# A change to a kernel

A Trainium2 kernel in raw Bass. Each change is traced through the code before it is run; then its result is given, and at the end why.

## The inputs

From the reference program:

~~~python
kernel_name = 'mk_recurrent_d2_jaxref_r8_f7e1cc'
~~~

The reference program's inputs, by name, type and shape:

~~~text
L0_attn_x: float32 [4, 256, 256]
L0_attn_Wq: float32 [256, 256]
L0_attn_Wk: float32 [256, 256]
L0_attn_Wv: float32 [256, 256]
L0_attn_Wo: float32 [256, 256]
L0_ffn_router_weight: float32 [16, 256]
L0_ffn_router_bias: float32 [16]
L0_ffn_gate_up_proj: float32 [16, 256, 512]
L0_ffn_gate_up_proj_bias: float32 [16, 512]
L0_ffn_down_proj: float32 [16, 256, 256]
L0_ffn_down_proj_bias: float32 [16, 256]
L1_attn_Wqk: float32 [256, 256]
L1_attn_bqk: float32 [256]
L1_attn_Wv: float32 [256, 256]
L1_attn_bv: float32 [256]
L1_attn_Wu: float32 [256, 256]
L1_attn_bu: float32 [256]
L1_attn_Wo: float32 [256, 256]
L1_attn_bo: float32 [256]
L1_attn_ln_g: float32 [256]
L1_attn_ln_b: float32 [256]
L1_ffn_router_w: float32 [256, 32]
L1_ffn_w_gate: float32 [32, 256, 96]
L1_ffn_w_up: float32 [32, 256, 96]
L1_ffn_w_down: float32 [32, 96, 256]
L1_ffn_ws_gate: float32 [256, 512]
L1_ffn_ws_up: float32 [256, 512]
L1_ffn_ws_down: float32 [512, 256]
~~~

## The kernel

This version passes the check below. Parts that the changes do not touch are left out, as marked.

~~~python
import concourse.bass as bass
from concourse import mybir
from contextlib import ExitStack
P = 128
D = 256
KD = D // P
TOK = 1024
NTT = TOK // P
TOPK = 4
HEADS, DH = 16, 16
BATCH, SEQ = 4, 256
HALF = 8
# ... lines 13 to 16 left out
LIMIT, ALPHA = 7.0, 1.702
EPS = 1e-5
PARTS = 2.0 ** 15
HALF_ROWS = P // 2
# ... lines 21 to 23 left out
NT0, NT1 = tiles_needed(E0, P), tiles_needed(E1, HALF_ROWS)
C_ID, C_IOTA, C_TOK, C_MASK, C_TRI, C_BD, C_PMOD, C_PART, C_HALF, C_END = (0, 128, 256, 264, 520, 648, 776, 777, 778, 779)
# ... lines 26 to 39 left out
    for w, scale in ((0, -np.float32(DH) ** -0.5), (1, np.float32(1.0))):
# ... lines 41 to 46 left out
def build_program(nc, x, consts, wqkv0, wo0, wr0, rb0, gub0, dnb0, gu0, dn0,
# ... lines 48 to 51 left out
    with ctx:
        def sb(name, shape, dt=f32):
            return ctx.enter_context(nc.sbuf_tensor(name, shape, dt))
# ... lines 55 to 57 left out
        ys_dram = [nc.dram_tensor(f"sorted_rows{n}", (nt * P, D), f32, kind="Internal").ap()
                   for n, nt in ((0, NT0), (1, NT1))]
        cst = sb("cst", [P, C_END])
        ident = cst[:, C_ID:C_ID + P]
# ... lines 62 to 67 left out
        maskz = cst[:, C_MASK:C_MASK + 2 * P]
# ... lines 69 to 72 left out
        ones_e = sb("ones_e", [P, E1])
        big = sb("experts", [P, E0 * KD * 2 * F0 + E0 * KD * D])
# ... lines 75 to 96 left out
        att = sb("att", [P, 8192])
        til = sb("til", [P, 5120])
# ... lines 99 to 102 left out
        heads_qk = [big[:, at:at + 4096].rearrange("p (w q t) -> p w q t", w=2, q=4) for at in (4096, 8192)]
# ... lines 104 to 111 left out
        xg = til[:, 0:1024].rearrange("p (s n) -> p s n", s=4)
        xgT = til[:, 1024:1536].rearrange("p (s k t) -> p s k t", s=2, k=KD)
        gbuf = til[:, 1536:2048].rearrange("p (s n) -> p s n", s=2)
        ubuf = til[:, 2048:2560].rearrange("p (s n) -> p s n", s=2)
        sig = til[:, 2560:3072].rearrange("p (s n) -> p s n", s=2)
        hT = til[:, 3584:4096].rearrange("p (s k t) -> p s k t", s=2, k=KD)
        ybuf = til[:, 4096:5120].rearrange("p (s n) -> p s n", s=4)
        xgT1 = til[:, 1024:2048].rearrange("p (s c k t) -> p s c k t", s=2, c=2, k=KD)
        rows_h = til[:, 2048:2560].rearrange("p (s c n) -> p s c n", s=2, c=2)
        sig1 = til[:, 2560:3072].rearrange("p (s c n) -> p s c n", s=2, c=2)
        hT1 = til[0:F1, 3584:4096].rearrange("p (s c t) -> p s c t", s=2, c=2)
        xn_free = xn[:, :, :].rearrange("p t n -> p (t n)")
        gu_second = [xn_free[:, n * 384:(n + 1) * 384] for n in range(4)]
# ... lines 125 to 131 stand in the diff
        shs = til[:, 2048:3072].rearrange("p (s t) -> p s t", s=2)
        a1T = til[:, 3072:3584].rearrange("p (s k t) -> p s k t", s=2, k=KD)
        fbuf = til[:, 3584:4096].rearrange("p (s n) -> p s n", s=2)
        fsig = til[:, 512:1536].rearrange("p (s n) -> p s n", s=4)
        rou = sb("rou", [P, 3584])
        ohs = [a.bitcast(bf16) for a in (big[:, 15360:15616], rou[:, 0:512])]
        sl4 = rou[:, 512:1536]
        amat = rou[:, 1536:3584].bitcast(fp16).rearrange("p (i h n j) -> p i h n j", i=NTT, h=2, j=2)
# ... lines 140 to 182 left out
        wtile = sb("wtile", [P, NT1])
        stk = sb("stk", [P, 2, 2, SEQ])
        ost = stk[:, 0, :, 0:P]
        wbs = [a.bitcast(fp16)
# ... lines 187 to 192 stand in the diff
        ps = ctx.enter_context(nc.psum_tensor("ps", [P, 8, 512], f32))
        psf = ps[:, :, :].rearrange("p b n -> p (b n)")
# ... lines 195 to 207 left out
        class Layer:
            def __init__(self, n):
# ... lines 210 to 224 left out
                self.wexp_out = sem(f"top_exps{n}")
# ... lines 226 to 230 left out
                self.lists = sem(f"lists_owners_weights{n}")
                self.xg_full = [sem(f"gathered{n}_{j}") for j in range(4)]
                self.xgT_done = sem(f"gathered_turned{n}")
                self.xgT_ready = sem(f"xgT_ready{n}")
# ... lines 235 to 257 left out
        L = [Layer(0), Layer(1)]
# ... lines 259 to 286 left out
        def run_tiles(s, stages):
            def slot4(work):
                return lambda t, j: work(t, t % 4)
            run_steps(s.NT, 4, [(lag, every, slot4(work)) for lag, every, work in stages])
# ... lines 291 to 295 left out
        def run_pairs(stages):
            run_steps(BATCH * HEADS // 2, BATCH * HEADS // 2, stages)
# ... lines 298 to 303 left out
        MIXED = (("up", 0), ("up", 1), ("keys", 0), ("up", 2), ("keys", 1), ("queries", 0), ("up", 3), ("keys", 2),
                 ("queries", 1), ("up", 4), ("keys", 3), ("queries", 2), ("up", 5), ("queries", 3))
        def place_head(eng, half, n):
            q, r, f = n // 8, n // 2 % 4, n % 2
            head = HALF * (4 * q + r)
# ... lines 309 to 314 stand in the diff
        def _(sp):
            x_rows = x.rearrange("(t p) d -> p t d", p=P)
# ... lines 317 to 341 left out
            def tile_weight(t):
                if t == 0:
                    sp.wait_ge(L[0].lists, 2)
# ... lines 345 to 350 left out
            def store_tiles(s):
                rows = ys_dram[s.n].rearrange("(t p) d -> t p d", p=P)
                def store(t, j):
                    sp.wait_ge(s.y_ready, t + 1)
                    sp.dma_start(rows[t], ybuf[:, j, :]).then_inc(s.y_stored[j], 16)
                def place_heads(half, k):
                    if k == 0:
                        sp.wait_ge(s_rope, NTT // 2 * (half + 1))
# ... lines 359 to 408 left out
        def _(po):
# ... lines 410 to 446 left out
            def rotate(i):
                at = slice(i % 2 * P, (i % 2 + 1) * P)
# ... lines 449 to 498 left out
        def _(ac):
# ... lines 500 to 502 left out
            def turned(s, i):
                ac.wait_ge(s.xT_done, i + 1)
                ac.activation(s.xnT[:, :, i * P:(i + 1) * P],
                              ps[:, i % 2, 0:D].rearrange("p (k t) -> p k t", k=KD), ACT.Copy).then_inc(s.xnT_ready, 1)
            def narrow(s, i):
                ac.wait_ge(s.nar_done, i + 1)
                to = v_rows[:, i, :] if s.n == 0 else u1r[:, i, :]
                ac.activation(to, ps[:, narrow_bank(s, i), 0:D], ACT.Copy).then_inc(s.nar_read, 1)
            def wide(s, i):
                ac.wait_ge(s.wide_done, i + 1)
                if s.n == 0:
                    ac.activation(qkT[:, i // 4, i % 4 // 2, i % 2, :], ps[:, 4 + i % 4, :], ACT.Copy).then_inc(s.wide_read, 1)
# ... lines 515 to 517 left out
            def top_exp(s):
                ac.wait_ge(s.lg_read, NTT // 2 + 1)
                ac.activation(wraw[:, :, :], wraw[:, :, :], ACT.Exp).then_inc(s.wexp_out, 1)
            def turn_and_project(s):
# ... lines 522 to 541 left out
                for upto in columns:
                    for i in upto:
                        ac.wait_ge(s.eq_ready, i + 1)
                        ac.activation(bmat[:, i, :, 0:s.NT, :], eqt[:, i, :, 0:s.NT, :], ACT.Copy, scale=tokid[:, i:i + 1]).then_inc(s.b_ready, 1)
                    if copied == s.n + 1 and s.n == 1:
                        top_exp(s)
                    wide(s, copied)
# ... lines 549 to 555 stand in the diff
                if i % 4 == 0:
                    ac.wait_ge(s_vst, (2, 8)[i // 4])
                ac.activation(vst[:, i, :, 0:DH], v_rows[:, i, :].rearrange("p (h d) -> p h d", d=DH), ACT.Copy).then_inc(s_vst, 1)
            def tiles(s):
                def turn(t, j):
# ... lines 561 to 567 stand in the diff
                    if p >= 2:
                        ac.wait_ge(s.gu_done, 2 * p - 2)
                    ac.activation(xgT1[:, p % 2, :, :, :], ps[:, p % 2, :].rearrange("p (c k t) -> p c k t", c=2, k=KD), ACT.Copy)\
# ... lines 571 to 577 stand in the diff
                    if p >= 2:
                        ac.wait_ge(s.h_ready, p - 1)
                    ac.activation(sig1[:, p % 2, :, 0:F1], ps[:, 2 + p % 2, 0:4 * F1].rearrange("p (c n) -> p c n", c=2)[:, :, 0:F1], ACT.Silu)\
                      .then_inc(s.sig_ready, 1)
                def copy_down(p):
                    t = 2 * p + 1
                    if p == 0:
                        ac.wait_ge(s_w1, 256)
                        ac.wait_ge(s.lists, 2)
                        ac.wait_ge(s_wo, BATCH)
# ... lines 588 to 594 left out
                    ac.activation(dn_second[t % 4], dn1_sb[:, bass.ds(e * D, D)], ACT.Copy).then_inc(s.dn_copied_act, 1)
                def weigh_two(p):
                    for t in (2 * p, 2 * p + 1):
                        weigh(t, t % 4)
                def weigh(t, j):
                    ac.wait_ge(s.y_done, t + 1 if s.n == 0 else t // 2 * 2 + 2)
                    if t >= 4:
# ... lines 602 to 614 stand in the diff
                        if k == 0:
                            ac.wait_ge(s_rope, NTT // 2 * (half + 1))
                        if 3 * k + 2 < 32:
                            place_head(ac, half, 3 * k + 2)
                def bias_rows(t, j):
                    if t == 14:
                        ac.wait_ge(s.rank_done, 4 + NTT)
                        ac.activation(wt_turned, ps[:, 4, :].bitcast(bf16), ACT.Copy).then_inc(s.wexp_out, 1)
                    if t in (17, 19, 21, 23):
                        b = (t - 17) // 2
                        ac.wait_ge(s.rank_done, 5 + NTT + b)
                        ac.activation(fsum2[:, 2 * b:2 * b + 2, :], ps[:, 5 - b % 2, :].rearrange("p (t n) -> p t n", t=2), ACT.Copy)\
                          .then_inc(s.wexp_out, 1)
                def row_silu(i, j):
                    ac.wait_ge(s_z, i * 3 + 3)
                    vu = rows1[:, 1:3, i, :]
                    ac.activation(vu, vu, ACT.Silu).then_inc(s_e, 1)
                if s.n == 1:
                    ac.wait_ge(s.xn_stored, 16 * NTT)
# ... lines 634 to 641 stand in the diff
                        if g == 0:
                            last_wide(0, 0)
# ... lines 644 to 654 left out
                        weigh_two(2 * g + 1)
                    def silu_rows(g):
# ... lines 657 to 672 stand in the diff
                if p >= 4:
                    ac.wait_ge(s_pv, p // 2 - 1)
                ac.activation(prT[2 * p % 8 + 1], ps[:, 5, 0:3 * P], ACT.Copy).then_inc(s_pTa, 1)
            def attended(n, j):
# ... lines 677 to 679 left out
                ac.activation(otb[:, n % 2 * SEQ:(n % 2 + 1) * SEQ], ps[:, 6, n % 2 * SEQ:(n % 2 + 1) * SEQ], ACT.Copy).then_inc(s_otr, 1)
            def turned0(n, j):
                ac.wait_ge(s_oT, n + 1)
                ac.activation(oTs[:, n % 2, :], ps[:, 7, 0:SEQ], ACT.Copy).then_inc(s_oTr, 1)
            def gate_tanh(b, j):
                ac.wait_ge(s_sum, b + 1)
# ... lines 686 to 693 stand in the diff
            tiles(L[1])
            ac.wait_ge(s_z, 3 * NTT)
            for b in range(BATCH):
                ac.activation(qexp[:, 2 * b:2 * b + 2, :], q1r[:, 2 * b:2 * b + 2, :], ACT.Exp).then_inc(s_qe, 1)
            def shared(n):
# ... lines 699 to 701 left out
                ac.activation(shs[:, n % 2, :], ps[:, n % 2, :], ACT.Silu).then_inc(s_shsig, 1)
# ... lines 703 to 722 left out
            for i in range(NTT):
# ... lines 724 to 731 left out
                ac.activation(fsig[:, i % 4, :], f1r[:, i, :], ACT.Silu).then_inc(L[1].fsig_ready, 1)
        @block.tensor
        def _(pe):
            now = [pe.alloc_register(f"expert_now{j}") for j in range(4)]
            before = [pe.alloc_register(f"expert_before{j}") for j in range(4)]
            def turn(s, i):
# ... lines 738 to 874 left out
            def tiles(s):
# ... lines 876 to 880 left out
                def experts(g, j):
# ... lines 882 to 889 left out
                def turn_two(p):
                    if p >= 2:
                        pe.wait_ge(s.xgT_ready, p - 1)
# ... lines 893 to 898 left out
                def up_two(p):
                    if p >= 2:
                        pe.wait_ge(s.h_ready, p - 1)
                    pe.wait_ge(s.xgT_ready, p + 1)
                    w = 2 * F1
                    for c in range(2):
                        t = 2 * p + c
                        at = slice(c * w, (c + 1) * w)
# ... lines 907 to 914 left out
                def turn_h_two(p):
                    if p == 0:
                        pe.wait_ge(s.wide_read, NTT)
                    pe.wait_ge(s.h_ready, p + 1)
# ... lines 919 to 923 left out
                def down_two(p):
                    if p >= 2:
                        pe.wait_ge(s.y_ready, 2 * p - 2)
                    if p == 1:
                        pe.wait_ge(s.lists, 3)
                    pe.wait_ge(s.hT_ready, p + 1)
                    for c in range(2):
                        t = 2 * p + c
                        at = slice(c * D, (c + 1) * D)
                        pe.wait_ge((s.dn_copied, s.dn_copied_act)[c], p + 1)
                        e = expert(t)
                        pe.matmul(ps[0:HALF_ROWS, 6 + p % 2, at], hT1[:, p % 2, c, 0:HALF_ROWS], dn[0:F1, bass.ds(e * D, D)],
                                  start=True, stop=True)
                        mm = pe.matmul(ps[HALF_ROWS:P, 6 + p % 2, at], hT1[:, p % 2, c, HALF_ROWS:P], dn_second[t % 4],
                                       start=True, stop=True)
                        mm.then_inc(s.y_done, 1)
                def turn(t, j):
                    pe.wait_ge(s.xg_full[j], (t + (4 - j)) * 4)
# ... lines 942 to 948 stand in the diff
                        pe.wait_ge(s.u_ready, t - 1)
                    b0, w = 2 + j % 2, 2 * s.F
                    pe.wait_ge(s.xgT_ready, t + 1)
                    pe.wait_ge(s.w_full[j], (t + (4 - j)) * 4)
                    for m in range(4):
                        for k in range(KD):
                            mm = pe.matmul(ps[:, b0, m * P:(m + 1) * P], gw[:, j, k * w + m * P:k * w + (m + 1) * P],
                                           xgT[:, j % 2, k, :], start=(k == 0), stop=(k == KD - 1))
                    mm.then_inc(s.gu_done, 1)
                def down(t, j):
                    if t == 0:
                        pe.wait_ge(s.wide_read, NTT)
                    if t >= 2:
                        pe.wait_ge(s.y_ready, t - 1)
                    if t == 1:
                        pe.wait_ge(s.lists, 3)
                    if t == 0:
                        pe.wait_ge(s_dn0, 80)
# ... lines 967 to 973 stand in the diff
                def bias_rows(t, j):
                    if t == 14:
# ... lines 976 to 979 left out
                    if t in (17, 19, 21, 23):
# ... lines 981 to 983 left out
                        pe.wait_ge(s.wexp_out, 2 + max(b - 1, 0))
# ... lines 985 to 988 left out
                def weights(t, j):
                    for i in (((0, 1, 2), (3, 4), (5, 6, 7), ()), (range(NTT), (), (), ()))[s.n][t] if t < 4 else ():
                        place_weights(s, i)
                def begin(t, j):
                    if t == 0:
                        wide(s, NTT - 1)
                    if t == 1 and s.n == 0:
                        pe.wait_ge(s.wide_read, 6)
                        pe.wait_ge(s_bsp, 1)
                        for m in range(4):
# ... lines 999 to 1008 stand in the diff
                        if g == 0:
                            begin(0, 0)
# ... lines 1011 to 1014 left out
                    def up_four(g):
                        up_two(2 * g)
                        up_two(2 * g + 1)
                        if g == 0:
                            weights(0, 0)
                    def down_four(g):
                        down_two(2 * g)
                        down_two(2 * g + 1)
                    run_double_tiles([(0, experts_of_four), (0, turn_four), (1, turn_h_four), (0, up_four), (1, down_four)])
# ... lines 1024 to 1029 stand in the diff
                    pe.wait_ge(s_heads[1], 16 * 32)
                if n >= 1:
                    pe.wait_ge(s_mx, 8 * n)
                at = n // 4 % 2 * SEQ
# ... lines 1034 to 1040 stand in the diff
            def dense(n, bank):
                for _ in range(n):
                    pe.matmul(ps[:, bank, :], ones_bf[:, :], ones_bf[:, :].unsqueeze(1).broadcast_to([P, 4, P]), start=True, stop=True)
            pe.wait_ge(s_cbf, 1)
            dense(18, 2)
            route(L[0])
# ... lines 1047 to 1058 stand in the diff
                    pe.wait_ge(L[0].y_ready, NT0)
                    pe.wait_ge(s_vst, 6)
# ... lines 1061 to 1083 left out
            def turn_rows(m, j):
# ... lines 1085 to 1098 left out
            def rows_ahead(turns, routers):
                def work(n, j):
                    if 0 in turns:
                        pe.wait_ge(s_mx, 4 * BATCH * HEADS // 2)
                    for i in turns:
                        turn(L[1], i)
# ... lines 1105 to 1111 stand in the diff
            route(L[1])
            tiles(L[1])
# ... lines 1114 to 1131 left out
            def keys_values(b):
                if b == 0:
                    pe.wait_ge(L[1].y_ready, NT1)
# ... lines 1135 to 1186 left out
        def _(ve):
# ... lines 1188 to 1193 left out
            def variances(s, h):
                ve.wait_ge(s_x[h], 16)
                for i in range(4 * h, 4 * h + 4):
                    ins = ve.bn_stats(bnst[:, i, :], xr[:, i, :])
                link(ins)
                for i in range(4 * h, 4 * h + 4):
                    ins = ve.bn_aggr(mv[:, i, :], bnst[:, i, :])
# ... lines 1201 to 1208 left out
            def picks(s, p):
                E = s.E
# ... lines 1211 to 1221 left out
                for i in (2 * p, 2 * p + 1):
                    ins = ve.max(top[:, i, :], lg[:, i, :])
                link(ins)
                for i in (2 * p, 2 * p + 1):
                    ins = ve.max_index(topi[:, i, :], top[:, i, :], lg[:, i, :])
# ... lines 1227 to 1241 left out
            def route(s):
                E, NT = s.E, s.NT
# ... lines 1244 to 1285 left out
                ins = ve.tensor_copy(texi[:, :], ps[:, 3, 384:384 + P])
                if s.n == 0:
                    ins = ve.tensor_scalar(selc[:, :], ps[0:96, 3, 384:384 + NT], pmod[0:96, :], None, ALU.is_equal)
                ins.then_inc(s.lists, 1)
                if s.n == 0:
                    bias_parts()
                ve.wait_ge(s.wexp_out, 1)
# ... lines 1293 to 1312 left out
            def bias_weights(t, j):
# ... lines 1314 to 1328 left out
            def weights(s):
                NT = s.NT
                def weight_columns(i):
                    for h in range(2):
                        ins = ve.tensor_tensor(pairs(s, i)[:, h, :, :].rearrange("p (a t) j -> p a t j", a=3),
                                               eqt[:, i, h, 0:NT, :].unsqueeze(1).broadcast_to([P, 3, NT, 2]),
                                               wq[:, i, h, :, :].unsqueeze(2).broadcast_to([P, 3, NT, 2]), ALU.mult)
                    ins.then_inc(s.ab_ready, 1)
                def work(t, j):
                    for i in ((range(6), (6, 7), ()), (range(NTT), (), ()))[s.n][t] if t < 3 else ():
                        weight_columns(i)
# ... lines 1340 to 1346 stand in the diff
                def bias_columns(t, j):
                    if t == 0:
                        ve.wait_ge(s.bcol_done, 1)
                        picked = ps[:, 5, 0:4 * NT0].rearrange("p (m t) -> p m t", m=4)
                        ve.tensor_copy(bcol[:, 0:2, :], picked[:, 0:2, :])
                        link(ve.tensor_scalar(bcol[:, 2:4, :], picked[:, 2:4, :], 1.0, None, ALU.add))
                def gate(t, j):
# ... lines 1354 to 1357 left out
                    ve.tensor_scalar(g2[:, 1, :], gu[:, 1, :], bcol[:, 1, t:t + 1], LIMIT, ALU.add, ALU.min).then_inc(s.g_ready, 1)
                    ve.tensor_scalar(u2[:, 0, :], gu[:, 2, :], bcol[:, 2, t:t + 1], LIMIT + 1.0, ALU.add, ALU.min)
                    ve.tensor_scalar(u2[:, 1, :], gu[:, 3, :], bcol[:, 3, t:t + 1], LIMIT + 1.0, ALU.add, ALU.min).then_inc(s.u_ready, 1)
                    ve.wait_ge(s.u_ready, t + 1)
                    ve.scalar_tensor_tensor(out=ubuf[:, j % 2, :], in0=ubuf[:, j % 2, :], scalar=1.0 - LIMIT, in1=gbuf[:, j % 2, :],
                                            op0=ALU.max, op1=ALU.mult).then_inc(s.h1_ready, 1)
                    ve.wait_ge(s.h1_ready, t + 1)
# ... lines 1365 to 1372 stand in the diff
                        ve.wait_ge(s.hT_done, p - 1)
                    ve.tensor_tensor(rows_h[:, p % 2, :, 0:F], sig1[:, p % 2, :, 0:F],
                                     ps[:, 2 + p % 2, 0:4 * F].rearrange("p (c n) -> p c n", c=2)[:, :, F:2 * F], ALU.mult).then_inc(s.h_ready, 1)
                def copy_gate_up(p):
                    if p == 0:
                        ve.wait_ge(s_w1, 256)
                        ve.wait_ge(s.lists, 2)
# ... lines 1380 to 1383 left out
                    for t in (2 * p, 2 * p + 1):
# ... lines 1385 to 1387 left out
                        ve.tensor_copy(gu_second[t % 4], gu1_sb[:, bass.ds(e * (KD * 2 * F), KD * 2 * F)]).then_inc(s.gu_copied, 1)
# ... lines 1389 to 1394 left out
                def turned_two(p):
# ... lines 1396 to 1398 left out
                    ve.tensor_copy(hT1[:, p % 2, :, :], ps[0:F, 4 + p % 2, 0:2 * P].rearrange("p (c t) -> p c t", c=2)).then_inc(s.hT_ready, 1)
                def row_bias(w):
                    def work(i, j):
# ... lines 1402 to 1406 left out
                        ve.tensor_tensor(row, row, b768_sb[:, w * D:(w + 1) * D], ALU.add).then_inc(s_z, 1)
                    return work
                def row_shift(i, j):
# ... lines 1410 to 1412 left out
                    ve.tensor_tensor(shift1[i // 4][:, i % 4, :], u1r[:, i, :], lnb_sb[:, :], ALU.mult).then_inc(s_rows, 1)
                def row_gain(i, j):
# ... lines 1415 to 1421 stand in the diff
                        turned_two(2 * g + 1)
                    def first_copies(g):
                        if g == 0:
                            copy_gate_up(0)
                            copy_gate_up(1)
                            weights(s)(0, 0)
# ... lines 1428 to 1443 left out
                    def products(g):
                        if g < NTT:
# ... lines 1446 to 1451 stand in the diff
            rows_normal(L[0], 0, 4, 1)
            variances(L[0], 1)
            rows_normal(L[0], 4, NTT, 2)
            ve.wait_ge(s_cst, 16)
            ve.tensor_copy(tri_bf[:, :], cst[:, C_TRI:C_TRI + P]).then_inc(s_cbf, 1)
            route(L[0])
# ... lines 1458 to 1470 stand in the diff
                    ve.wait_ge(s_pv, p // 2 - 1)
                ve.tensor_copy(prT[2 * p % 8], ps[:, 4, 0:3 * P]).then_inc(s_pTr, 1)
            def scale_rows(n, j):
# ... lines 1474 to 1477 left out
                ve.tensor_tensor(ost.rearrange("p t (h d) -> p t h d", d=DH), o[:, :, :, 0:DH],
                                 rec[:, :, :].unsqueeze(3).broadcast_to([P, 2, HALF, DH]), ALU.mult).then_inc(s_on, 1)
            def row_sums(b, j):
                for c in range(4):
                    ve.wait_ge(s_four[c], 32 * (b + 1))
                rows = slice(2 * b, 2 * b + 2)
                ve.tensor_tensor(fsum[:, rows, :], fsum[:, rows, :], fsum2[:, rows, :], ALU.add).then_inc(s_sum, 1)
            def gate0(b, j):
                ve.wait_ge(s_fe, b + 1)
                ve.scalar_tensor_tensor(out=fsil, in0=ftanh, scalar=1.0, in1=fsum[:, 2 * b:2 * b + 2, :], op0=ALU.add, op1=ALU.mult).then_inc(s_sil, 1)
            def residual(b, j):
                ve.wait_ge(s_sil, b + 1)
                ve.wait_ge(s_wo, b + 1)
                ve.scalar_tensor_tensor(out=fsil, in0=fsil, scalar=0.5, in1=ps[:, 7, :].rearrange("p (t n) -> p t n", t=2),
                                        op0=ALU.mult, op1=ALU.mult).then_inc(s_s, 1)
            def add_residual(b, j):
                ve.wait_ge(s_s, b + 1)
                rows = xr[:, bass.ds(b * 2, 2), :]
                ve.tensor_tensor(rows, rows, fsil, ALU.add).then_inc(s_x1, 1)
            def row_stats(b, j):
                ve.wait_ge(s_x1, b + 1)
                for tt in range(2):
                    ve.bn_stats(bnst[:, bass.ds(b * 2 + tt, 1), :].rearrange("p o n -> p (o n)"),
                                xr[:, bass.ds(b * 2 + tt, 1), :].rearrange("p o n -> p (o n)")).then_inc(s_x1n, 1)
            def row_moments(n):
                t0, t1 = EARLY_ROWS[n]
                ve.wait_ge(s_x1n, t1)
                for i in range(t0, t1):
                    ins = ve.bn_aggr(mv[:, i, :], bnst[:, i, :])
                link(ins)
                ve.tensor_scalar(sd[:, t0:t1], mv[:, t0:t1, 1], EPS, None, ALU.add).then_inc(L[1].ve_ready, 1)
            def rows_ahead(n):
                t0, t1 = EARLY_ROWS[n]
                ve.wait_ge(L[1].sd_ready, n + 1)
                for i in range(t0, t1):
                    ve.tensor_scalar(xn[:, i, :], xr[:, i, :], mv[:, i, 0:1], rstd[:, i:i + 1], ALU.subtract, ALU.mult)\
# ... lines 1514 to 1520 stand in the diff
                       (35, ONCE, lambda n, j: rows_ahead(1)),
                       (36, ONCE, lambda n, j: choices(L[1], 0)), (36, ONCE, lambda n, j: gate0(BATCH - 1, j))])
# ... lines 1523 to 1527 left out
            def elu(b):
# ... lines 1529 to 1531 left out
                ve.scalar_tensor_tensor(out=q1r[:, two, :], in0=q1r[:, two, :], scalar=0.0, in1=qexp[:, two, :],
                                        op0=ALU.max, op1=ALU.add).then_inc(s_row1, 1)
            def shared(n):
                ve.wait_ge(s_shsig, n + 1)
                ve.tensor_tensor(shg[:, n // 4, n % 4, :], shs[:, n % 2, :], ps[:, 2 + n % 2, :], ALU.mult).then_inc(s_shr, 1)
            def combine(i):
# ... lines 1538 to 1540 left out
                ve.tensor_tensor(f1r[:, i, :], four[:, 0, :], four[:, 1, :], ALU.add).then_inc(s_f1, 1)
            elu(0)
            elu(1)
            for what, n in MIXED:
# ... lines 1545 to 1550 left out
                elif what == "keys":
# ... lines 1552 to 1554 left out
                    ve.tensor_tensor(kvb[:, n % 2, :, :], ps[:, 6 + n % 2, 0:D].rearrange("p (g n) -> p g n", g=2),
                                     bdiag.unsqueeze(1).broadcast_to([P, 2, P]), ALU.mult).then_inc(s_kvr, 1)
                else:
                    ve.wait_ge(s_a1, n + 1)
                    for tt in range(2):
                        ins = ve.bn_stats(bnst[:, 2 * n + tt, :], a1r[:, 2 * n + tt, :])
                    if n == BATCH - 1:
                        link(ins)
            for i in range(NTT):
                ins = ve.bn_aggr(mv[:, i, :], bnst[:, i, :])
            link(ins)
            ve.tensor_scalar(sd[:, :], mv[:, :, 1], EPS, None, ALU.add).then_inc(L[1].ve_ready, 1)
# ... lines 1567 to 1570 left out
            def mark(ins):
                chain[0] += 1
                ins.then_inc(s_dve, 1)
# ... lines 1574 to 1578 left out
                done["scale", i] = mark(ve.tensor_tensor(a1r[:, i, :], a1r[:, i, :], u1r[:, i, :], ALU.mult))
# ... lines 1580 to 1611 left out
def kernel(**inputs):
# ... lines 1613 to 1616 left out
    def rows(w):
        return np.ascontiguousarray(w.reshape(-1, P, w.shape[-1]).transpose(1, 0, 2))
    def experts(w):
# ... lines 1620 to 1653 left out
~~~

## The check

Each version is built for the chip and then run in the instruction-level simulator with its race detector on. The run must end, and the outputs must be finite and agree with the reference within bounds. A version can fail by a data race, a semaphore race, a deadlock, NaN or inf, wrong values, a read of memory that it has not written, or a refusal by the build. The simulator fills memory that was never written with NaN and refuses most reads of bytes that still belong to an earlier tile.

## Change 1, to the kernel above

~~~diff
--- before.py
+++ after.py
@@ -125,7 +125,7 @@
         wqkv_free = wqkv_sb[:, :, :].rearrange("p k n -> p (k n)")
         xg1 = [xg[:, n, :] for n in range(4)] + [wqkv_free[:, n * D:(n + 1) * D] for n in range(4)]
         dn_second = [wo0_sb[0:F1, n, :] for n in range(2)] + [xn_free[0:F1, 1536 + n * D:1536 + (n + 1) * D] for n in range(2)]
-        pr = [til[:, 384 * n:384 * (n + 1)] for n in range(6)]
+        pr_more = sb("pr_more", [P, 384])
         prT = [til[:, 384 * n:384 * (n + 1)] for n in range(6, 9)] + [big[:, 14336 + 384 * n:14336 + 384 * (n + 1)] for n in range(5)]
         otb = til[:, 3584:4096]
         shg = big[:, 6144:10240].rearrange("p (h m t) -> p h m t", h=2, m=4)
@@ -187,6 +187,11 @@
                for a in [rou[:, 384 * n:384 * (n + 1)] for n in range(4)] + [til[:, 4096:4480], til[:, 4480:4864]]
                + [stk[:, n, :, :].rearrange("p w t -> p (w t)")[:, 0:384] for n in range(2)]]
         shift1 = (rou[:, 2048:3072].rearrange("p (t n) -> p t n", t=4), stk.rearrange("p a w t -> p (a w) t"))
+        xnT0_free = att[:, 6144:8192]
+        pr_ahead = ([rou[:, 2048 + 384 * n:2048 + 384 * (n + 1)] for n in range(4)]
+                    + [stk[:, 1, :, :].rearrange("p w t -> p (w t)")[:, 0:384], pr_more[:, :]]
+                    + [xn_free[:, 384 * n:384 * (n + 1)] for n in range(5)] + [xnT0_free[:, 384 * n:384 * (n + 1)] for n in range(5)])
+        pr_ring = [til[:, 384 * n:384 * (n + 1)] for n in range(6)] + pr_ahead[8:16]
         mxs = sb("mxs", [P, 6, 2])
         ahead = sb("tables_ahead", [P, 1])
         rec = sb("rec", [P, 2, HALF])
@@ -309,6 +314,15 @@
             eng.dma_start(heads_qk[half][32 * r + HALF * f:32 * r + HALF * (f + 1), :, q, :],
                           qkT[head:head + HALF, half, f, :, :]).then_inc(s_heads[half], 16)
         EARLY_ROWS = ((0, 4), (4, 6), (6, 8))
+        AHEAD = 16
+        AHEAD_TILE = 31
+        AHEAD_BANKS = (1, 4, 5, 7)
+        def probs_of(h):
+            return pr_ahead[h] if h < AHEAD else pr_ring[(h - AHEAD) % len(pr_ring)]
+        def heads_at(t):
+            h = t - AHEAD_TILE - 1
+            return () if h < 0 else (h, h + 1) if t == NT0 - 1 else (h,)
+        assert [h for t in range(NT0) for h in heads_at(t)] == list(range(AHEAD))
         ONCE = BATCH * HEADS // 2
         block = ctx.enter_context(nc.Block())
         @block.sync
@@ -549,7 +563,8 @@
                     copied += 1
                 if s.n == 0:
                     top_exp(s)
-                ac.activation(ahead[:, :], ones_e[:, 0:1], (ACT.Sigmoid, ACT.Silu)[s.n])
+                if s.n == 1:
+                    ac.activation(ahead[:, :], ones_e[:, 0:1], ACT.Silu)
                 for i in range(copied, NTT - 1):
                     wide(s, i)
             def value_columns(i):
@@ -561,7 +576,7 @@
                     ac.wait_ge(s.xgT_done, t + 1)
                     if t >= 2:
                         ac.wait_ge(s.gu_done, t - 1)
-                    ac.activation(xgT[:, j % 2, :, :], ps[:, j % 2, 0:D].rearrange("p (k t) -> p k t", k=KD), ACT.Copy)\
+                    ac.activation(xgT[:, j % 2, :, :], ps[:, 0, j % 2 * D:(j % 2 + 1) * D].rearrange("p (k t) -> p k t", k=KD), ACT.Copy)\
                       .then_inc(s.xgT_ready, 1)
                 def turn_two(p):
                     ac.wait_ge(s.xgT_done, 2 * p + 2)
@@ -571,7 +586,7 @@
                       .then_inc(s.xgT_ready, 1)
                 def gate(t, j):
                     ac.wait_ge(s.g_ready, t + 1)
-                    ac.activation(sig[:, j % 2, 0:s.F], gbuf[:, j % 2, :], ACT.Sigmoid, scale=ALPHA)\
+                    ac.activation(sig[:, j % 2, 0:s.F], gbuf[:, j % 2, :], ACT.Tanh, scale=ALPHA / 2)\
                       .then_inc(s.sig_ready, 1)
                 def gate_two(p):
                     ac.wait_ge(s.gu_done, 2 * p + 2)
@@ -602,13 +617,11 @@
                         ac.wait_ge(s.y_stored[j], (t - j) * 4)
                     if t == 0:
                         ac.wait_ge(s.lists, 3)
-                    y = ps[:, 6 + t % 2, 0:D] if s.n == 0 else ps[:, 6 + t // 2 % 2, t % 2 * D:(t % 2 + 1) * D]
+                    y = ps[:, 6, t % 2 * D:(t % 2 + 1) * D] if s.n == 0 else ps[:, 6 + t // 2 % 2, t % 2 * D:(t % 2 + 1) * D]
                     ac.activation(ybuf[:, j, :], y, ACT.Copy, scale=wtile[:, t:t + 1])\
                       .then_inc(s.y_ready, 1)
                     if s.n == 0 and (34 <= t < 38 or t >= NT0 - 4):
                         value_columns(t - 34 if t < 38 else t - (NT0 - 8))
-                    if s.n == 0 and t == NT0 - 3:
-                        ac.activation(ahead[:, :], ones_e[:, 0:1], ACT.Exp)
                 def place_heads(t, j):
                     if 15 <= t < 26 or 27 <= t < 38:
                         half, k = t // 27, t - (15, 27)[t // 27]
@@ -634,8 +647,11 @@
                 def last_wide(t, j):
                     if t == 0:
                         wide(s, NTT - 1)
+                def probs_ahead(t, j):
+                    for h in heads_at(t):
+                        probs_of_head(h)
                 if s.n == 0:
-                    run_tiles(s, [(0, 1, turn), (0, 1, last_wide), (4, 1, weigh), (1, 1, gate), (1, 1, place_heads), (2, 1, bias_rows)])
+                    run_tiles(s, [(0, 1, turn), (0, 1, last_wide), (4, 1, weigh), (1, 1, gate), (1, 1, place_heads), (2, 1, bias_rows), (2, 1, probs_ahead)])
                 else:
                     def turn_four(g):
                         turn_two(2 * g)
@@ -657,16 +673,19 @@
                         if g < NTT:
                             row_silu(g, 0)
                     run_double_tiles([(0, turn_four), (1, copy_second), (2, weigh_second), (0, gate_four), (2, silu_rows), (1, weigh_first), (0, copy_first)])
+            def probs_of_head(h):
+                ac.wait_ge(s_mx, h * 2 + 2)
+                for tt, cols in ((0, slice(0, P)), (1, slice(P, 3 * P))):
+                    ins = ac.activation(probs_of(h)[:, cols], probs_of(h)[:, cols], ACT.Exp,
+                                        bias=mxs[:, h % 6, tt:tt + 1], scale=-1.0)
+                ins.then_inc(s_exp, 1)
             turn_and_project(L[0])
             tiles(L[0])
             def probs(half):
                 def work(p, j):
                     h = 2 * p + half
-                    ac.wait_ge(s_mx, h * 2 + 2)
-                    for tt, cols in ((0, slice(0, P)), (1, slice(P, 3 * P))):
-                        ins = ac.activation(pr[h % len(pr)][:, cols], pr[h % len(pr)][:, cols], ACT.Exp,
-                                            bias=mxs[:, h % len(pr), tt:tt + 1], scale=-1.0)
-                    ins.then_inc(s_exp, 1)
+                    if h >= AHEAD:
+                        probs_of_head(h)
                 return work
             def probs_turned_act(p, j):
                 ac.wait_ge(s_pT, 2 * p + 2)
@@ -686,8 +705,8 @@
                 ac.activation(ftanh, fsum[:, 2 * b:2 * b + 2, :], ACT.Tanh, scale=0.5).then_inc(s_fe, 1)
             def turned_rows(*tiles):
                 return lambda n, j: [turned(L[1], i) for i in tiles]
-            run_pairs([(13, 8, lambda b, j: gate_tanh(b, j) if b < BATCH - 1 else None), (1, 1, probs(1)), (2, 1, probs_turned_act),
-                       (8, 4, turned0), (0, 1, probs(0)), (4, 2, attended),
+            run_pairs([(13, 8, lambda b, j: gate_tanh(b, j) if b < BATCH - 1 else None), (-3, 1, probs(1)), (2, 1, probs_turned_act),
+                       (8, 4, turned0), (-4, 1, probs(0)), (4, 2, attended),
                        (33, ONCE, turned_rows(0, 1)), (34, ONCE, turned_rows(2, 3)), (34, ONCE, lambda n, j: gate_tanh(BATCH - 1, j)),
                        (37, ONCE, turned_rows(4, 5))])
             turn_and_project(L[1])
@@ -942,7 +961,7 @@
                     if t >= 2:
                         pe.wait_ge(s.xgT_ready, t - 1)
                     for k in range(KD):
-                        mm = pe.transpose(ps[:, j % 2, k * P:(k + 1) * P], xg[:, j, k * P:(k + 1) * P], ident)
+                        mm = pe.transpose(ps[:, 0, j % 2 * D + k * P:j % 2 * D + (k + 1) * P], xg[:, j, k * P:(k + 1) * P], ident)
                     mm.then_inc(s.xgT_done, 1)
                 def up(t, j):
                     if t >= 2:
@@ -967,7 +986,7 @@
                     pe.wait_ge(s.h_ready, t + 1)
                     e = pe.snap((now if j == 0 else before)[j], min_val=0, max_val=s.E - 1)
                     for k in range(s.KF):
-                        mm = pe.matmul(ps[:, 6 + j % 2, 0:D], hT[0:s.FP, j % 2, k, :],
+                        mm = pe.matmul(ps[:, 6, j % 2 * D:(j % 2 + 1) * D], hT[0:s.FP, j % 2, k, :],
                                        dn[0:s.FP, bass.ds(e * (s.KF * D) + k * D, D)],
                                        start=(k == 0), stop=(k == s.KF - 1))
                     mm.then_inc(s.y_done, 1)
@@ -999,10 +1018,10 @@
                             mm = pe.matmul(ps[:, 5, m * NT0:(m + 1) * NT0], gub_bf[:, m * P:(m + 1) * P], selc[:, :], start=True, stop=True)
                         mm.then_inc(s.bcol_done, 1)
                 if s.n == 0:
-                    def first_heads(t, j):
-                        if t == NT0 - 1:
-                            scores(0, 0)
-                    run_tiles(s, [(1, 1, up), (0, 1, turn), (0, 4, experts), (0, 1, begin), (1, 1, weights), (1, 1, bias_rows), (3, 1, first_heads), (3, 1, down)])
+                    def heads_ahead(t, j):
+                        if t >= AHEAD_TILE and (t - AHEAD_TILE) % 4 == 0:
+                            scores((t - AHEAD_TILE) // 4, 0)
+                    run_tiles(s, [(1, 1, up), (0, 1, turn), (0, 4, experts), (0, 1, begin), (1, 1, weights), (1, 1, bias_rows), (3, 1, down), (1, 1, heads_ahead)])
                 else:
                     def turn_four(g):
                         turn_two(2 * g)
@@ -1024,6 +1043,8 @@
             def scores(n, j):
                 if n == 0:
                     pe.wait_ge(s_heads[0], 16 * 32)
+                    pe.wait_ge(L[0].wexp_out, 2 + BATCH)
+                if n == AHEAD // 4:
                     pe.wait_ge(L[0].xgT_ready, NT0)
                     pe.wait_ge(L[0].u_ready, NT0)
                 if n == 8:
@@ -1034,7 +1055,7 @@
                 for tt, cols in ((0, slice(0, P)), (1, slice(P, 3 * P))):
                     for r in range(4):
                         rows = slice(32 * r, 32 * r + DH)
-                        mm = pe.matmul(ps[:, r, cols], heads_qk[n // 8][rows, 0, n % 4, at + tt * P:at + (tt + 1) * P],
+                        mm = pe.matmul(ps[:, AHEAD_BANKS[r] if n < AHEAD // 4 else r, cols], heads_qk[n // 8][rows, 0, n % 4, at + tt * P:at + (tt + 1) * P],
                                        heads_qk[n // 8][rows, 1, n % 4, at:at + (tt + 1) * P], start=True, stop=True)
                         if tt == 1:
                             mm.then_inc(s_sc, 1)
@@ -1047,12 +1068,14 @@
             tiles(L[0])
             pe.wait_ge(s_small1, 48)
             def turn_probs(p, j):
+                if p == 0:
+                    pe.wait_ge(s_mx, 2 * AHEAD)
                 for h in (2 * p, 2 * p + 1):
                     pe.wait_ge(s_exp, h + 1)
                     if p >= 1:
                         pe.wait_ge((s_pTr, s_pTa)[h % 2], p)
                     for n in range(3):
-                        mm = pe.transpose(ps[:, 4 + h % 2, n * P:(n + 1) * P], pr[h % len(pr)][:, n * P:(n + 1) * P], ident)
+                        mm = pe.transpose(ps[:, 4 + h % 2, n * P:(n + 1) * P], probs_of(h)[:, n * P:(n + 1) * P], ident)
                     mm.then_inc(s_pT, 1)
             def attend(n, j):
                 if n == 0:
@@ -1105,7 +1128,7 @@
                     for i in routers:
                         router(L[1], i)
                 return work
-            run_pairs([(0, 2, lambda n, j: scores(n, j) if n >= 1 else None), (2, 1, turn_probs), (8, 4, turn_rows),
+            run_pairs([(-4, 2, lambda n, j: scores(n, j) if n >= AHEAD // 4 else None), (2, 1, turn_probs), (8, 4, turn_rows),
                        (13, 8, project0(0)), (13, 8, project0(1)), (7, 4, turn_back), (4, 2, attend),
                        (33, ONCE, rows_ahead((0, 1), ())), (34, ONCE, rows_ahead((2, 3), ())), (35, ONCE, rows_ahead((), (0, 1))),
                        (36, ONCE, rows_ahead((), (2, 3))), (37, ONCE, rows_ahead((4, 5), (4, 5)))])
@@ -1340,7 +1363,7 @@
                     if t == (3, 2)[s.n]:
                         ve.wait_ge(s.rank_done, 3 + NTT)
                         link(ve.tensor_reduce(wtile[:, 0:NT], ps[:, 7, D:D + 3 * NT].rearrange("p (a t) -> p t a", a=3), AX.X, ALU.add))
-                        ve.tensor_scalar(wtile[:, 0:NT], wtile[:, 0:NT], 1.0 / PARTS, None, ALU.mult).then_inc(s.lists, 1)
+                        ve.tensor_scalar(wtile[:, 0:NT], wtile[:, 0:NT], (0.5 / PARTS, 1.0 / PARTS)[s.n], None, ALU.mult).then_inc(s.lists, 1)
                 return work
             def tiles(s):
                 F = s.F
@@ -1365,8 +1388,8 @@
                     ve.wait_ge(s.sig_ready, t + 1)
                     if t >= 2:
                         ve.wait_ge(s.y_done, t - 1)
-                    ve.tensor_tensor(hT[:, j % 2, :, :], ubuf[:, j % 2, :].rearrange("p (m t) -> p m t", m=2),
-                                     sig[:, j % 2, :].rearrange("p (m t) -> p m t", m=2), ALU.mult).then_inc(s.h_ready, 1)
+                    ve.scalar_tensor_tensor(out=hT[:, j % 2, :, :], in0=sig[:, j % 2, :].rearrange("p (m t) -> p m t", m=2), scalar=1.0,
+                                            in1=ubuf[:, j % 2, :].rearrange("p (m t) -> p m t", m=2), op0=ALU.add, op1=ALU.mult).then_inc(s.h_ready, 1)
                 def gate_two(p):
                     ve.wait_ge(s.sig_ready, p + 1)
                     if p >= 2:
@@ -1415,7 +1438,12 @@
                     ve.wait_ge(s_rows, 2 * i + 1)
                     ve.tensor_tensor(u1r[:, i, :], u1r[:, i, :], lng_sb, ALU.mult).then_inc(s_rows, 1)
                 if s.n == 0:
-                    run_tiles(s, [(1, 1, bias_columns), (1, 1, gate), (0, 1, weights(s)), (0, 1, bias_weights)])
+                    def heads_ahead(t, j):
+                        if t == AHEAD_TILE + 3:
+                            ve.wait_ge(s_rope, NTT)
+                        for h in heads_at(t):
+                            smallest_of_head(h)
+                    run_tiles(s, [(1, 1, bias_columns), (1, 1, gate), (0, 1, weights(s)), (0, 1, bias_weights), (1, 1, heads_ahead)])
                 else:
                     def turned_four(g):
                         turned_two(2 * g)
@@ -1446,6 +1474,17 @@
                             row_shift(g, 0)
                             row_gain(g, 0)
                     run_double_tiles([(0, first_copies), (1, turned_four), (0, gate_four), (0, copy_four), (1, biases), (3, products)])
+            def smallest_of_head(h):
+                ve.wait_ge(s_sc, h + 1)
+                if h >= 6:
+                    ve.wait_ge(s_exp, h - 5)
+                if h >= AHEAD + 6:
+                    ve.wait_ge(s_pT, h - len(pr_ring) + 1)
+                bank = AHEAD_BANKS[h % 4] if h < AHEAD else h % 4
+                for tt, cols in ((0, slice(0, P)), (1, slice(P, 3 * P))):
+                    ve.tensor_tensor_reduce(out=probs_of(h)[:, cols], in0=ps[:, bank, cols], in1=maskz[:, (1 - tt) * P:2 * P],
+                                            scale=1.0, scalar=3.0e38, op0=ALU.add, op1=ALU.min,
+                                            accum_out=mxs[:, h % 6, tt:tt + 1]).then_inc(s_mx, 1)
             link(ve.memset(ones_e[:, :], 1.0))
             ve.memset(ones_bf[:, :], 1.0).then_inc(s_cbf, 1)
             variances(L[0], 0)
@@ -1458,13 +1497,8 @@
             tiles(L[0])
             def smallest(p, j):
                 for h in (2 * p, 2 * p + 1):
-                    ve.wait_ge(s_sc, h + 1)
-                    if h >= len(pr):
-                        ve.wait_ge(s_pT, h - len(pr) + 1)
-                    for tt, cols in ((0, slice(0, P)), (1, slice(P, 3 * P))):
-                        ve.tensor_tensor_reduce(out=pr[h % len(pr)][:, cols], in0=ps[:, h % 4, cols], in1=maskz[:, (1 - tt) * P:2 * P],
-                                                scale=1.0, scalar=3.0e38, op0=ALU.add, op1=ALU.min,
-                                                accum_out=mxs[:, h % len(pr), tt:tt + 1]).then_inc(s_mx, 1)
+                    if h >= AHEAD:
+                        smallest_of_head(h)
             def probs_turned(p, j):
                 ve.wait_ge(s_pT, 2 * p + 1)
                 if p >= 4:
@@ -1514,7 +1548,7 @@
                       .then_inc(L[1].xn_ready, 1)
             def first(work):
                 return lambda b, j: work(b, j) if b < BATCH - 1 else None
-            run_pairs([(0, 1, smallest), (2, 1, probs_turned), (13, 8, first(gate0)), (17, 8, row_stats), (13, 8, residual), (15, 8, add_residual),
+            run_pairs([(-4, 1, smallest), (2, 1, probs_turned), (13, 8, first(gate0)), (17, 8, row_stats), (13, 8, residual), (15, 8, add_residual),
                        (7, 4, scale_rows), (12, 8, first(row_sums)),
                        (30, ONCE, lambda n, j: row_moments(0)), (32, ONCE, lambda n, j: rows_ahead(0)),
                        (33, ONCE, lambda n, j: row_moments(1)), (33, ONCE, lambda n, j: row_sums(BATCH - 1, j)),
~~~

### Trace

1. Hunks in diff order.
- `pr` goes; `pr_more` [P,384] is added.
- `pr_ahead` has 16 slots: `rou` 2048:3584, `stk[:,1]`, `pr_more`, `xn_free` 0:1920, `att` 6144:8064. `pr_ring` has 14 slots: `til` 0:2304 plus `pr_ahead[8:16]`.
- `AHEAD` helpers and their assertion are added.
- ACT: the Sigmoid and Exp table preloads are dropped. The L0 turn copy reads bank 0 halves, `gate` becomes Tanh, `weigh` reads bank 6 halves, and `probs_ahead` and `probs_of_head` are added. Lags become -3 and -4.
- PE: the L0 transpose goes to bank 0 halves and `down` to bank 6 halves. `heads_ahead` uses banks 1, 4, 5, 7. The waits in `scores` change, `turn_probs` waits on `s_mx`, and `scores` gets lag -4.
- VE: `wtile` takes 0.5/PARTS, the `hT` product becomes (tanh+1)*u, and `smallest_of_head` runs inside the tiles.

2. Does the assertion hold? `heads_at(32)` is (0,), and the last trip must give (14,15), so NT0-1 = 46 and NT0 = 47. The definition of `tiles_needed` and E0 are left out. Four picks of 1024 tokens over 128 rows give 32 tiles, and 15 more for 16 experts gives 47. The author's assertion agrees with that, though E0 itself is unseen.

3. Is the arithmetic right? sigmoid(a*x) = 0.5*(1+tanh(a*x/2)). Tanh has scale `ALPHA / 2`, the product is (sig+1)*ubuf, and the missing 0.5 enters through `wtile`, which scales y in `weigh`. Whether the bias rows use `wtile` is in left-out lines 1314 to 1328; the printed `weight_columns` reads `wq`. `scalar_tensor_tensor` has two SBUF inputs, both starting at partition 0, so it is legal.

4. Do the head counts meet? PE calls `scores(0..3)` at t = 31, 35, 39, 43, lag 1. VE takes head 0 at t = 32 and heads 14 and 15 at t = 46. `scores(1)` waits `s_mx` 8, which means heads 0 to 3, taken by VE at t = 32..35. VE reaches t = 35 in step 36, and PE issues `scores(1)` in step 36 after `down(33)`. VE gate(35) needs up(35), which PE issues at the start of step 36. No cycle appears there. At the last trip, `scores(3)` at t = 43 waits for head 11 at t = 43, and up(43) is earlier in the same PE step. That closes too.

5. Negative lags: `run_steps` is left out. If steps start at 0, `scores` with lag -4 skips n = 0 and 1, and `probs` and `smallest` skip p < 4. All of these are below `AHEAD`, so nothing is lost either way.

6. Slot reuse in the ring: head 30 takes slot 0 after head 16 and waits `s_pT` >= 30-14+1 = 17, so head 16 is turned. Head 22 takes slot 6, which is `pr_ahead[8]`, and waits `s_pT` 9, so head 8 is turned. Head 29 takes slot 13, `pr_ahead[15]`, and waits 16. `mxs` slot h%6 is guarded by `s_exp` h-5. The last heads in `xn` are 50 to 52. `rows_ahead(0)` on VE comes in step 32, after `probs_turned` waited for `s_pT` above 53. These reuses are ordered.

7. Banks of the early heads: 4 and 5 were last used by `bias_rows`, whose ACT copies raise `wexp_out` to 6, and `scores(0)` waits 2+4 = 6. Bank 7 held the weight columns, whose VE read ends with `lists` 3, and `down(1)` waits 3. Bank 1 had wide or route traffic before. `scores(4)` waits `s_mx` 32, `xgT_ready` 47 and `u_ready` 47, which covers banks 0 to 3, and `turn_probs` waits 32 for banks 4 and 5.

8. Bank 0 now holds both transposes. Can turn(t) on PE write one half while ACT reads the other? The wait `xgT_ready, t - 1` in turn alone leaves ACT turn(t-1) open. In PE's stage list, `up` (lag 1) stands before `turn`: up(t-1) waits `xgT_ready` >= t, so the copy of t-1 is complete before turn(t) is issued. With the stages taken in list order, bank 0 is serialised.

9. Bank 6 now holds both y halves. PE step k runs up(k-1), turn(k), down(k-3). Take t = 10, step 13. `down(10)` writes `ps[:, 6, 0:256]`, waiting `y_ready` >= 9 and `h_ready` >= 11. `y_ready` 9 means weigh(0..8). Weigh(9) reads `ps[:, 6, 256:512]` after `y_done` >= 10, which down(9) gives in PE step 12. Does anything else order weigh(9) before down(10)?

10. ACT step k runs turn(k), weigh(k-4), gate(k-1), so weigh(9) is in ACT step 13. `h_ready` 11 needs gate(10), ACT step 11. up(12) in PE step 13 needs `xgT_ready` 13, which is turn(12), ACT step 12. Both precede weigh(9). In the other direction, ACT turn(13) waits for PE turn(13), which PE issues just before down(10). So ACT enters weigh(9) while PE goes on to down(10), with no wait between them. The same holds at t = 2 (`y_ready` 1, weigh(1) open) and at t = 46 (`y_ready` 45, weigh(45) open).

11. Is that a fault when the bytes differ? The PSUM page of the Trainium skill says two engines touching the same bank and quadrant at once collide even at disjoint columns, and asks for a guard by bank. Before the change, y alternated between banks 6 and 7, so `y_ready, t - 1` was enough. Elsewhere the kernel respects banks: the L1 `weigh` waits `t // 2 * 2 + 2`, so both halves of the pair are written before either is read, and `down(1)` waits `lists` 3 for a VE read at columns D onward of bank 7. Nothing printed does this for the L0 bank 6.

12. Remaining places: `stk[:,1]` held a `wbs` slot and `rou` 2048 onward held `amat`, both consumed before t = 31 through `wexp_out` 6; `rtmp`, also in `rou`, is ordered by VE's wait for `s_rope`. The earlier uses of `att` 6144:8064 stand in left-out lines, and its name makes it L0's `xnT`, last read by the projections at the start of the tiles. `pr_more` is written by VE for head 5 before ACT reads it through `s_mx`.

13. Weighing: the arithmetic, head counts and ring reuse close on printed lines, and bank 0 closes by stage order. Bank 6 stays open from t = 2 on, with a PE write against an ACT read of the same bank and partitions. The forecast is a PSUM bank conflict between `down(t)` and `weigh(t-1)`. A wrong bias scale or an unseen use of `att` ranks below it.

Verdict before the run: it fails with a data race (chance of passing: 23 in 100).

### Result

The version failed with a data race.

~~~text
PsumBankConflict: PSUM bank conflict (core 0): Activation READ(ps) and the earlier PE WRITE(ps) both use PSUM bank 6, partitions 0-31, and nothing orders them: the earlier instruction is PE instruction #212 and engine Activation is only synchronized with PE instructions through #210.
Prior Instruction I-3432 :  PE Matmult out=[dt.float32@ps_set+3328:[[4096, 128], [1, 256]]] in=[dt.float32@experts_set:R[PE_tmp_3430][[24576, 128], [1, 256]], dt.float32@til_set+3968:[[5120, 128], [1, 128]]] start_tensor_calc=False stop_tensor_calc=True tile_size=(128, 128) tile_position=(0, 0)  update:S[down_done0]++1
Current Instruction I-1572 : ACT Activation wait:S[lists_owners_weights0]>=3 out=[dt.float32@til_set+4096:[[5120, 128], [1, 256]]] in=[dt.float32@ps_set+3072:[[4096, 128], [1, 256]], 0, dt.float32@wtile_set:[[48, 128], [1, 1]], 0] func=ActivationFunctionType.Copy  update:S[weighted_ready0]++1
~~~

## Trying a fix

Step 9 of the trace found it: the bank 6 write at `ps` offset 3328 is `down(1)`, and the read at 3072 is `weigh(0)`. The overlap therefore starts at t = 1, which `t >= 2` leaves unguarded. `down(t)` needs `y_ready` of t.

~~~diff
--- before.py
+++ after.py
@@ -978,6 +978,6 @@
                     if t == 0:
                         pe.wait_ge(s.wide_read, NTT)
-                    if t >= 2:
-                        pe.wait_ge(s.y_ready, t - 1)
+                    if t >= 1:
+                        pe.wait_ge(s.y_ready, t)
                     if t == 1:
                         pe.wait_ge(s.lists, 3)
~~~

Each `down(t)` now follows `weigh(t - 1)`, and `y_done` already orders the reverse. The new risk is a deadlock. In step t + 3, ACT needs `turn(t + 3)` and the earlier `down(t - 1)`; PE issues both before `down(t)`, so the wait closes. For t = 1, `lists` reaches 3 in the preceding step. What stays open are the left-out uses of `att` and bank 1 by the early heads, which the first fault may have hidden. Chance of passing: 80 in 100.

The patched version passed the check.

The run confirms that waiting for `y_ready` of t closes the bank 6 conflict at every tile; the patched version was not run on a chip. It cures the fault. What it gives up is the overlap of `down(t)` with `weigh(t - 1)`, which one shared bank does not allow. The forecast's deadlock argument takes step order from the left-out `run_steps`. The printed lines show no second place to mend.

## Why change 1 failed

The deciding rule is in the PSUM page of the Trainium skill: two engines on one bank and quadrant need an order, even at disjoint columns. Before the change `6 + j % 2` sent neighbouring tiles to different banks, so a wait for the tile two back was enough.

A chip could be harmed too: the same page says TensorE writing while ScalarE reads raises `PSUM_COLLISION`, mostly with wrong data read. Nothing ordered the two, so overlap is plausible (not run).

The trace in hindsight. The forecast was right, by the right cause. Steps 9 to 11 decided it.

Step 13 is false in "stays open from t = 2 on". It opens at t = 1, since `down(1)` carried no `y_ready` wait. Step 5 is false for `probs(1)`: its lag is -3, so with steps from 0 it skips p < 3, not p < 4. Those heads are below `AHEAD` as well, so nothing is lost.

Step 2 took `NT0` from the assertion with `E0` unseen, step 5 rested on the left-out `run_steps`, step 12 guessed at `att` from its name, and step 7 left bank 1 vague. The patched version keeps these parts and passed, so none of them fails the check.

To carry over. When a change moves alternating PSUM outputs from two banks into halves of one bank, recheck every reuse wait. Where the two engines share a quadrant, each write must be ordered after the previous tile's read or, as for the L1 `weigh`, before it, including on the first trips that an `if` skips. The order may come from the write's own wait or from an earlier wait on the same engine, as `up` gives it for bank 0 here.
